# A change to a kernel

A Trainium2 kernel in Tile for eight cores. Each change is traced through the code before it is run; then its result is given, and at the end why.

## The inputs

From the reference program:

~~~python
kernel_name = 'mk_adj_resnorm_d1_adj_r2_9131c3'
_drawn_inputs = setup_float32
def setup_float32(seed: int=0):
    np.random.seed(seed)
    _w = jnp.asarray
    def _rec_inputs():
        import jax
        import jax.numpy as jnp
        _gk = jax.random.key(0)
        x = -0.0005963 + 1.001 * jax.random.normal(jax.random.fold_in(_gk, 1), (2048, 256), jnp.float32)
        _a = jax.random.bernoulli(jax.random.fold_in(_gk, 2), 0.00390625, (2048, 2048))
        _af = _a.astype(jnp.float32)
        adj = _af
        return (x, adj)
    x, adj = _rec_inputs()
    def _L0_gnn_setup():
        import jax, jax.numpy as jnp
        import numpy as np
        N = 3072
        D_IN = 256
        D_OUT = 256
        DENSITY = 0.005
        key = jax.random.key(0)
        ks = jax.random.split(key, 12)
        x = jax.random.normal(ks[0], (N, D_IN), dtype=jnp.float32)
        adj_a = (jax.random.uniform(ks[1], (N, N)) < DENSITY).astype(jnp.float32)
        adj_b = (jax.random.uniform(ks[2], (N, N)) < DENSITY).astype(jnp.float32)
        W_sa = jax.random.normal(ks[3], (D_IN, D_OUT), dtype=jnp.float32) * (1.414 / np.sqrt(D_IN + D_OUT))
        a_sa = jax.random.normal(ks[4], (1, 2 * D_OUT), dtype=jnp.float32) * (1.414 / np.sqrt(1 + 2 * D_OUT))
        stdv = 1.0 / np.sqrt(D_OUT)
        W_gcnb = jax.random.uniform(ks[5], (D_IN, D_OUT), minval=-stdv, maxval=stdv, dtype=jnp.float32)
        b_gcnb = jax.random.uniform(ks[6], (D_OUT,), minval=-stdv, maxval=stdv, dtype=jnp.float32)
        s = 1.0 / np.sqrt(2 * D_IN)
        Wa = jax.random.uniform(ks[7], (1, 2 * D_IN), minval=-s, maxval=s, dtype=jnp.float32)
        ba = jax.random.uniform(ks[8], (1,), minval=-s, maxval=s, dtype=jnp.float32)
        Wb = jax.random.uniform(ks[9], (1, 2 * D_IN), minval=-s, maxval=s, dtype=jnp.float32)
        bb = jax.random.uniform(ks[10], (1,), minval=-s, maxval=s, dtype=jnp.float32)
        return {'x': x, 'adj_a': adj_a, 'adj_b': adj_b, 'W_sa': W_sa, 'a_sa': a_sa, 'W_gcnb': W_gcnb, 'b_gcnb': b_gcnb, 'Wa': Wa, 'ba': ba, 'Wb': Wb, 'bb': bb}
    _L0_gnn_all = _L0_gnn_setup()
    _L0_gnn_in = {k: v for k, v in _L0_gnn_all.items() if k in ('W_sa', 'a_sa', 'W_gcnb', 'b_gcnb', 'Wa', 'ba', 'Wb', 'bb')}
    del _L0_gnn_all
    return {'x': x, 'adj': adj, 'L0_gnn_W_sa': _L0_gnn_in['W_sa'], 'L0_gnn_a_sa': _L0_gnn_in['a_sa'], 'L0_gnn_W_gcnb': _L0_gnn_in['W_gcnb'], 'L0_gnn_b_gcnb': _L0_gnn_in['b_gcnb'], 'L0_gnn_Wa': _L0_gnn_in['Wa'], 'L0_gnn_ba': _L0_gnn_in['ba'], 'L0_gnn_Wb': _L0_gnn_in['Wb'], 'L0_gnn_bb': _L0_gnn_in['bb']}
def setup_float32(seed=0):
    import zlib
    import numpy as np
    out = dict(_drawn_inputs(seed))
    spreads = {}
    factors = {'L0_gnn_a_sa': 2.762, 'L0_gnn_b_gcnb': 8.0, 'L0_gnn_Wa': 2.769}
    for name, (base, spread) in spreads.items():
        noise = np.random.default_rng([zlib.crc32(name.encode()), seed]).standard_normal(out[name].shape)
        drawn = base * np.exp(spread * noise) if base else spread * noise
        out[name] = jnp.asarray(drawn.astype(out[name].dtype))
    for name, factor in factors.items():
        out[name] = (out[name] * factor).astype(out[name].dtype)
    return out
def setup_inputs():
    return {k: jnp.asarray(v).astype(jnp.bfloat16) for k, v in setup_float32(0).items()}
~~~

## The kernel

This version passes the check below.

~~~python
import concourse.bass as bass
import concourse.tile as tile
from concourse import mybir
from concourse.libnrt import PhysicalAddress, get_dma_mask_from_physical, logical_to_physical_core_id
from concourse.masks import make_identity
F32 = mybir.dt.float32
BF = mybir.dt.bfloat16
ALU = mybir.AluOpType
ACTF = mybir.ActivationFunctionType
ENG = mybir.EngineType
GROUPS = [list(range(8))]
GS = 264
HS = 258
def input_shard_spec():
    return {
        "adj": (("core_a", "core_b", "hbm"), None),
        "x": (("core_a", "core_b", "hbm"), None),
    }
def kernel(tc, ins, outs):
    nc = tc.nc
    x, adj = ins["x"], ins["adj"]
    W, a = ins["L0_gnn_W_sa"], ins["L0_gnn_a_sa"]
    Wg, bg = ins["L0_gnn_W_gcnb"], ins["L0_gnn_b_gcnb"]
    Wa, ba, Wb, bb = ins["L0_gnn_Wa"], ins["L0_gnn_ba"], ins["L0_gnn_Wb"], ins["L0_gnn_bb"]
    out = outs[0]
    with (
        tc.sbuf_pool(name="const", bufs=1) as cp,
        tc.sbuf_pool(name="work", bufs=2) as wp,
        tc.psum_pool(name="ps_tr", bufs=2) as ptr,
        tc.psum_pool(name="ps_acc", bufs=1) as pacc,
        tc.manual_schedule(engines={ENG.PE, ENG.SP, ENG.Activation, ENG.DVE, ENG.Pool}),
    ):
        xo = cp.tile([128, 2, 256], BF, name="xo")
        W_sb = cp.tile([128, 2, 256], BF, name="W_sb")
        Wg_sb = cp.tile([128, 2, 256], BF, name="Wg_sb")
        adj_sb = [cp.tile([128, 2, 1024], BF, name=f"adj{t}") for t in range(2)]
        a_row = cp.tile([1, 512], BF, name="a_row")
        wrow = cp.tile([8, 128], BF, name="wrow")
        brow = cp.tile([1, 258], BF, name="brow")
        adj_v = adj.rearrange("(p t) (g j) -> t p g j", t=2, g=2)
        nc.sync.dma_start(out=xo[:], in_=x.rearrange("(p t) d -> p t d", t=2))
        nc.scalar.dma_start(out=a_row[:], in_=a[:, :])
        nc.sync.dma_start(out=W_sb[:], in_=W.rearrange("(k p) o -> p k o", p=128))
        nc.sync.dma_start(out=Wg_sb[:], in_=Wg.rearrange("(k p) o -> p k o", p=128))
        nc.sync.dma_start(out=adj_sb[0][:, 0], in_=adj_v[0][:, 0])
        for l, w in enumerate((Wa, Wb)):
            nc.sync.dma_start(out=wrow[4 * l : 4 * l + 4, :], in_=w.rearrange("o (h f) -> (o h) f", h=4))
        nc.sync.dma_start(out=adj_sb[0][:, 1], in_=adj_v[0][:, 1])
        nc.sync.dma_start(out=adj_sb[1][:], in_=adj_v[1])
        nc.sync.dma_start(out=brow[:, 0:256], in_=bg.rearrange("(o f) -> o f", o=1))
        nc.sync.dma_start(out=brow[:, 256:257], in_=ba.rearrange("(o f) -> o f", o=1))
        nc.sync.dma_start(out=brow[:, 257:258], in_=bb.rearrange("(o f) -> o f", o=1))
        wu = cp.tile([128, 512], BF, name="wu")
        nc.vector.memset(wu[:], 0.0)
        ones = cp.tile([1, 128], BF, name="ones")
        nc.vector.memset(ones[:], 1.0)
        mhalf = cp.tile([128, 1], F32, name="mhalf")
        nc.vector.memset(mhalf[:], -0.5)
        ident = cp.tile([128, 128], BF, name="ident")
        make_identity(nc, ident[:])
        warm = cp.tile([128, 1], F32, name="warm")
        nc.scalar.activation(out=warm[:], in_=mhalf[:], func=ACTF.Exp)
        my_g = [cp.tile([128, GS], BF, name=f"my_g{t}") for t in range(2)]
        my_h = [cp.tile([128, HS], BF, name=f"my_h{t}") for t in range(2)]
        all_g = [cp.tile([128, 8, GS], BF, name=f"all_g{t}") for t in range(2)]
        all_h = [cp.tile([128, 8, HS], BF, name=f"all_h{t}") for t in range(2)]
        y_all = [cp.tile([128, 8, 256], BF, name=f"y_all{t}") for t in range(2)]
        for t in range(2):
            nc.vector.memset(my_g[t][:, 256:GS], 0.0)
            nc.vector.memset(my_h[t][:, 256:HS], 0.0)
        for t in range(2):
            nc.gpsimd.memset(y_all[t][:], 0.0)
        wu_ps = pacc.tile([128, 512], F32, name="tps")
        for _ in range(5):
            nc.tensor.matmul(wu_ps[:], lhsT=wu[:, 0:128], rhs=wu[:], start=True, stop=True)
        with tc.collective(
            replica_groups=GROUPS,
            shared_outs=[t[:] for t in (*all_g, *all_h, *y_all)],
            sems=6,
        ) as cc:
            def spread(sem, every, mine):
                inc = cc.remote_dma_broadcast_einops(every, mine, remote_sem=cc.sems[sem], repeat="R p d -> S p R d")
                cc.wait_inc(cc.sems[sem], inc, acquire=[every])
            def to_rank0(sem, every):
                for arm in tc.SwitchCoreId([ENG.Pool]):
                    rank = arm.logical % 8
                    chip = arm.logical - rank
                    def phys(lg):
                        return logical_to_physical_core_id(lg, arm.node_id_4, trn_type="TRN2")
                    root = phys(chip)
                    if rank:
                        pa = PhysicalAddress.from_phys(root, node_id=arm.node_id_4)
                        cc.remote_dma(
                            every[:, rank, :], every[:, 0, :], remote_sem=cc.sems[sem], pid=pa.pnc, routing_id=pa.rid,
                            dma_engine_mask=get_dma_mask_from_physical(arm.pa.phys, root))
                    else:
                        inc = sum(get_dma_mask_from_physical(phys(chip + r), root).bit_count() for r in range(1, 8))
                        cc.wait_inc(cc.sems[sem], inc, acquire=[every[:]])
            xoT_ps = ptr.tile([128, 2, 2, 128], BF, name="aT_ps")
            xoT = cp.tile([128, 2, 2, 128], BF, name="xoT")
            for k in range(2):
                for t in range(2):
                    nc.tensor.transpose(xoT_ps[:, k, t, :], xo[:, t, k * 128 : (k + 1) * 128], ident[:])
            nc.scalar.copy(out=xoT[:, 0], in_=xoT_ps[:, 0])
            nc.vector.tensor_copy(out=xoT[:, 1], in_=xoT_ps[:, 1])
            aB = pacc.tile([128, 512], F32, name="misc")
            nc.tensor.matmul(aB[:], lhsT=ones[:], rhs=a_row[:], start=True, stop=True)
            w32 = cp.tile([128, 2, 2], F32, name="w32")
            junk = [cp.tile([128, 256], F32, name=f"junk{k}") for k in range(2)]
            def fold_a(l):
                for k in range(2):
                    nc.vector.scalar_tensor_tensor(
                        out=junk[k][:], in0=W_sb[:, k, :], scalar=1.0, in1=aB[:, l * 256 : (l + 1) * 256],
                        op0=ALU.mult, op1=ALU.mult, accum_out=w32[:, k, l : l + 1],
                    )
            fold_a(1)
            wr = cp.tile([128, 2, 1], BF, name="wr")
            nc.vector.tensor_copy(out=wr[:], in_=w32[:, :, 1:2])
            G = [pacc.tile([128, 260], F32, name=f"G{t}") for t in range(2)]
            U = [pacc.tile([128, 260], F32, name=f"U{t}") for t in range(2)]
            def own(ps, c, t, cols, first):
                n = cols.shape[-1]
                for k in range(2):
                    nc.tensor.matmul(ps[:, c : c + n], lhsT=xoT[:, k, t, :], rhs=cols[:, k, :],
                                     start=(first and k == 0), stop=(k == 1), skip_group_check=True)
            for t in range(2):
                own(U[t], 0, t, W_sb, True)
            for t in range(2):
                own(G[t], 0, t, Wg_sb, True)
            nc.scalar.copy(out=my_g[0][:, 0:256], in_=G[0][:, 0:256])
            for t in range(2):
                own(U[t], 256, t, wr, False)
            q = cp.tile([128, 2], F32, name="q")
            for t in range(2):
                nc.scalar.activation(out=q[:, t : t + 1], in_=U[t][:, 256:257], func=ACTF.Exp, scale=-0.01)
                hi = my_g[0][:, 260 + 2 * t : 261 + 2 * t]
                nc.vector.tensor_scalar(out=hi, in0=U[t][:, 256:257], scalar1=-0.99, scalar2=None, op0=ALU.mult)
                nc.vector.scalar_tensor_tensor(out=my_g[0][:, 261 + 2 * t : 262 + 2 * t], in0=U[t][:, 256:257],
                                               scalar=-0.99, in1=hi, op0=ALU.mult, op1=ALU.subtract)
            wT = pacc.tile([128, 2, 2, 2], BF, name="tps")
            cols = cp.tile([128, 2, 2, 2], BF, name="cols")
            nc.tensor.transpose(wT[:].rearrange("p l h k -> p (l h k)"), wrow[:], ident[0:8, 0:8])
            nc.vector.tensor_copy(out=cols[:].rearrange("p h k l -> p l h k"), in_=wT[:])
            for t in range(2):
                own(G[t], 256, t, cols[:, 0], False)
                nc.vector.tensor_copy(out=my_g[t][:, 256:258], in_=G[t][:, 256:258])
            spread(0, all_g[0][:], my_g[0][:])
            nc.vector.tensor_copy(out=my_g[1][:, 0:256], in_=G[1][:, 0:256])
            spread(1, all_g[1][:], my_g[1][:])
            nc.scalar.activation(out=my_h[0][:, 0:256], in_=U[0][:, 0:256], func=ACTF.Copy, scale=q[:, 0:1])
            nc.vector.tensor_copy(out=my_h[0][:, 256:257], in_=q[:, 0:1])
            spread(2, all_h[0][:], my_h[0][:])
            nc.vector.tensor_scalar(out=my_h[1][:, 0:256], in0=U[1][:, 0:256], scalar1=q[:, 1:2],
                                    scalar2=None, op0=ALU.mult)
            nc.vector.tensor_copy(out=my_h[1][:, 256:257], in_=q[:, 1:2])
            spread(3, all_h[1][:], my_h[1][:])
            aT = [[cp.tile([128, 4, 2, 128], BF, name=f"aT{b}{g}") for g in range(2)] for b in range(2)]
            E1 = [[cp.tile([128, 4, 2, 128], BF, name=f"E{b}{g}") for g in range(2)] for b in range(2)]
            eT = [[cp.tile([128, 4, 2, 128], BF, name=f"eT{b}{g}") for g in range(2)] for b in range(2)]
            def transposes(t, g):
                ps = ptr.tile([128, 2, 4, 128], BF, name="aT_ps")
                for b in range(2):
                    for r in range(4):
                        nc.tensor.transpose(
                            ps[:, b, r, :],
                            adj_sb[t][:, g, r * 256 : (r + 1) * 256].rearrange("p (q b) -> p b q", b=2)[:, b, :],
                            ident[:])
                nc.scalar.copy(out=aT[0][g][:, :, t, :], in_=ps[:, 0])
                nc.vector.tensor_copy(out=aT[1][g][:, :, t, :], in_=ps[:, 1])
            transposes(0, 0)
            fold_a(0)
            wlB = cp.tile([128, 2, 128], BF, name="wlB")
            nc.vector.tensor_copy(out=wlB[:], in_=w32[:, :, 0:1].to_broadcast([128, 2, 128]))
            transposes(0, 1)
            slB = pacc.tile([128, 260], F32, name="misc")
            for k in range(2):
                nc.tensor.matmul(slB[:, 0:256], lhsT=wlB[:, k], rhs=xoT[:, k].rearrange("p t i -> p (t i)"),
                                 start=(k == 0), stop=(k == 1), skip_group_check=True)
            for t in range(2):
                own(slB, 256 + t, t, wlB[:, :, 0:1], False)
            el = cp.tile([128, 2], F32, name="el")
            nc.scalar.activation(out=el[:], in_=slB[:, 256:258], func=ACTF.Exp, scale=0.01)
            eps = cp.tile([128, 2], F32, name="eps")
            nc.vector.tensor_scalar(out=eps[:], in0=el[:], scalar1=1e-5, scalar2=None, op0=ALU.mult)
            transposes(1, 0)
            transposes(1, 1)
            nb = cp.tile([128, 8, 2], F32, name="nb")
            parts = all_g[0][:, :, 260:264].rearrange("p r (b l) -> p l r b", l=2)
            nc.vector.tensor_tensor(out=nb[:], in0=parts[:, 0], in1=parts[:, 1], op=ALU.add)
            def weights(b, g):
                for r4 in range(4):
                    nc.scalar.activation(out=E1[b][g][:, r4].rearrange("p t i -> p (t i)"), in_=slB[:, 0:256],
                                         func=ACTF.Exp, scale=-0.99, bias=nb[:, g * 4 + r4, b : b + 1])
                nc.vector.scalar_tensor_tensor(out=eT[b][g][:], in0=aT[b][g][:], scalar=0.0, in1=E1[b][g][:],
                                               op0=ALU.not_equal, op1=ALU.min)
            Gs = [pacc.tile([128, 260], F32, name=f"G{t}") for t in range(2)]
            Us = [pacc.tile([128, 260], F32, name=f"U{t}") for t in range(2)]
            def mm(ps, w, v, n, t, b, g, first, last):
                for r4 in range(4):
                    nc.tensor.matmul(ps[:, 0:n], lhsT=w[b][g][:, r4, t, :], rhs=v[b][:, g * 4 + r4, 0:n],
                                     start=(first and r4 == 0), stop=(last and r4 == 3), skip_group_check=True)
            att = cp.tile([128, 2, 2], F32, name="att")
            iatt = cp.tile([128, 2, 2], F32, name="iatt")
            zg = [cp.tile([128, 256], F32, name=f"zg{t}") for t in range(2)]
            def gate():
                for t in range(2):
                    own(Gs[t], 256, t, cols[:, 1], False)
                    nc.tensor.matmul(Gs[t][:, 0:258], lhsT=ones[:], rhs=brow[:], start=False, stop=True, skip_group_check=True)
                    nc.scalar.activation(out=att[:, t], in_=Gs[t][:, 256:258], func=ACTF.Tanh, scale=0.5)
                nc.vector.tensor_scalar(out=att[:], in0=att[:], scalar1=0.5, scalar2=0.5, op0=ALU.mult, op1=ALU.add)
                nc.vector.tensor_scalar(out=iatt[:, 1], in0=att[:, :, 0], scalar1=1e-30, scalar2=None, op0=ALU.max)
                nc.vector.reciprocal(out=iatt[:, 0], in_=iatt[:, 1])
                nc.vector.tensor_tensor(out=iatt[:, 1], in0=iatt[:, 0], in1=eps[:], op=ALU.mult)
            hs = [slice(h * 128, (h + 1) * 128) for h in range(2)]
            z = [cp.tile([128, 256], F32, name=f"z{t}") for t in range(2)]
            th = [cp.tile([128, 256], F32, name=f"th{t}") for t in range(2)]
            y = [cp.tile([128, 256], F32, name=f"y{t}") for t in range(2)]
            rstd = [cp.tile([128, 1], F32, name=f"rstd{t}") for t in range(2)]
            mv = [cp.tile([128, 2], F32, name=f"mv{t}") for t in range(2)]
            def combine(t):
                den = wp.tile([128, 1], F32, name="den")
                nc.vector.tensor_scalar(out=den[:], in0=Us[t][:, 256:257], scalar1=iatt[:, 0, t : t + 1],
                                        scalar2=iatt[:, 1, t : t + 1], op0=ALU.mult, op1=ALU.add)
                c = wp.tile([128, 1], F32, name="c")
                nc.vector.reciprocal(out=c[:], in_=den[:])
                for s in hs:
                    nc.vector.scalar_tensor_tensor(out=z[t][:, s], in0=Us[t][:, s], scalar=c[:], in1=zg[t][:, s],
                                                   op0=ALU.mult, op1=ALU.add)
                    nc.scalar.activation(out=th[t][:, s], in_=z[t][:, s], func=ACTF.Tanh, scale=0.5)
            def moments(t):
                st = wp.tile([128, 2, 6], F32, name="st")
                for h, s in enumerate(hs):
                    nc.vector.scalar_tensor_tensor(out=y[t][:, s], in0=th[t][:, s], scalar=0.5, in1=xo[:, t, s],
                                                   op0=ALU.mult, op1=ALU.add)
                    nc.vector.bn_stats(out=st[:, h, :], in_=y[t][:, s])
                nc.vector.bn_aggr(out=mv[t][:], in_=st[:])
                ve = wp.tile([128, 1], F32, name="ve")
                nc.vector.tensor_scalar(out=ve[:], in0=mv[t][:, 1:2], scalar1=1e-5, scalar2=None, op0=ALU.add)
                nc.gpsimd.tensor_tensor(out=rstd[t][:], in0=ve[:], in1=mhalf[:], op=ALU.pow)
            def emit(t):
                nc.vector.tensor_scalar(out=y_all[t][:, 0, :], in0=y[t][:], scalar1=mv[t][:, 0:1], scalar2=rstd[t][:],
                                        op0=ALU.subtract, op1=ALU.mult)
                to_rank0(4 + t, y_all[t])
                nc.sync.dma_start(out=out.rearrange("(r p t) d -> t p r d", r=8, t=2)[t], in_=y_all[t][:])
            weights(0, 0)
            weights(0, 1)
            for b in range(2):
                for g in range(2):
                    for t in range(2):
                        mm(Gs[t], aT, all_g, 258, t, b, g, b == 0 and g == 0, False)
            weights(1, 0)
            gate()
            weights(1, 1)
            for t in range(2):
                nc.scalar.activation(out=zg[t][:], in_=Gs[t][:, 0:256], func=ACTF.Copy, scale=att[:, t, 1:2])
            for g in range(2):
                for t in range(2):
                    mm(Us[t], eT, all_h, 257, t, 0, g, g == 0, False)
            for t in range(2):
                for g in range(2):
                    mm(Us[t], eT, all_h, 257, t, 1, g, False, g == 1)
            combine(0)
            moments(0)
            combine(1)
            emit(0)
            moments(1)
            emit(1)
~~~

## The check

Each version is built for the chip and then run in the instruction-level simulator with its race detector on. The run must end, and the outputs must be finite and agree with the reference within bounds. A version can fail by a data race, a semaphore race, a deadlock, NaN or inf, wrong values, a read of memory that it has not written, or a refusal by the build. The simulator fills memory that was never written with NaN and refuses most reads of bytes that still belong to an earlier tile. Tile gives a tile its slot at its first write; tiles of one tag take their slots in the order in which the code first writes them, while other ready work may be reordered; a deadlock over slots is found when the kernel is built.

## Change 1, to the kernel above

~~~diff
--- before.py
+++ after.py
@@ -33,55 +33,56 @@
         xo = cp.tile([128, 2, 256], BF, name="xo")
         W_sb = cp.tile([128, 2, 256], BF, name="W_sb")
         Wg_sb = cp.tile([128, 2, 256], BF, name="Wg_sb")
-        adj_sb = [cp.tile([128, 2, 1024], BF, name=f"adj{t}") for t in range(2)]
+        adj_sb = [[cp.tile([128, 1024], BF, name=f"adj{t}{g}") for g in range(2)] for t in range(2)]
         a_row = cp.tile([1, 512], BF, name="a_row")
         wrow = cp.tile([8, 128], BF, name="wrow")
         brow = cp.tile([1, 258], BF, name="brow")
-        adj_v = adj.rearrange("(p t) (g j) -> t p g j", t=2, g=2)
+        adj_v = adj.rearrange("(p t) (g j) -> t g p j", t=2, g=2)
+        for l, w in enumerate((Wa, Wb)):
+            nc.gpsimd.dma_start(out=wrow[4 * l : 4 * l + 4, :], in_=w.rearrange("o (h f) -> (o h) f", h=4))
         nc.sync.dma_start(out=xo[:], in_=x.rearrange("(p t) d -> p t d", t=2))
         nc.scalar.dma_start(out=a_row[:], in_=a[:, :])
         nc.sync.dma_start(out=W_sb[:], in_=W.rearrange("(k p) o -> p k o", p=128))
         nc.sync.dma_start(out=Wg_sb[:], in_=Wg.rearrange("(k p) o -> p k o", p=128))
-        nc.sync.dma_start(out=adj_sb[0][:, 0], in_=adj_v[0][:, 0])
-        for l, w in enumerate((Wa, Wb)):
-            nc.sync.dma_start(out=wrow[4 * l : 4 * l + 4, :], in_=w.rearrange("o (h f) -> (o h) f", h=4))
-        nc.sync.dma_start(out=adj_sb[0][:, 1], in_=adj_v[0][:, 1])
-        nc.sync.dma_start(out=adj_sb[1][:], in_=adj_v[1])
+        for t, g in ((0, 0), (0, 1), (1, 0)):
+            nc.sync.dma_start(out=adj_sb[t][g][:], in_=adj_v[t, g])
         nc.sync.dma_start(out=brow[:, 0:256], in_=bg.rearrange("(o f) -> o f", o=1))
         nc.sync.dma_start(out=brow[:, 256:257], in_=ba.rearrange("(o f) -> o f", o=1))
         nc.sync.dma_start(out=brow[:, 257:258], in_=bb.rearrange("(o f) -> o f", o=1))
-        wu = cp.tile([128, 512], BF, name="wu")
+        nc.sync.dma_start(out=adj_sb[1][1][:], in_=adj_v[1, 1])
+        wu = cp.tile([128, 128], BF, name="wu")
         nc.vector.memset(wu[:], 0.0)
+        mhalf = cp.tile([128, 1], F32, name="mhalf")
+        nc.vector.memset(mhalf[:], -0.5)
         ones = cp.tile([1, 128], BF, name="ones")
         nc.vector.memset(ones[:], 1.0)
-        mhalf = cp.tile([128, 1], F32, name="mhalf")
-        nc.vector.memset(mhalf[:], -0.5)
         ident = cp.tile([128, 128], BF, name="ident")
         make_identity(nc, ident[:])
         warm = cp.tile([128, 1], F32, name="warm")
         nc.scalar.activation(out=warm[:], in_=mhalf[:], func=ACTF.Exp)
-        my_g = [cp.tile([128, GS], BF, name=f"my_g{t}") for t in range(2)]
-        my_h = [cp.tile([128, HS], BF, name=f"my_h{t}") for t in range(2)]
+        my_g = cp.tile([128, 2, GS], BF, name="my_g")
+        my_h = cp.tile([128, 2, HS], BF, name="my_h")
         all_g = [cp.tile([128, 8, GS], BF, name=f"all_g{t}") for t in range(2)]
         all_h = [cp.tile([128, 8, HS], BF, name=f"all_h{t}") for t in range(2)]
-        y_all = [cp.tile([128, 8, 256], BF, name=f"y_all{t}") for t in range(2)]
+        y_all = [[cp.tile([128, 4, 256], BF, name=f"y_all{t}{h}") for h in range(2)] for t in range(2)]
+        nc.vector.memset(my_g[:, :, 256:GS], 0.0)
+        nc.vector.memset(my_h[:, :, 256:HS], 0.0)
         for t in range(2):
-            nc.vector.memset(my_g[t][:, 256:GS], 0.0)
-            nc.vector.memset(my_h[t][:, 256:HS], 0.0)
-        for t in range(2):
-            nc.gpsimd.memset(y_all[t][:], 0.0)
-        wu_ps = pacc.tile([128, 512], F32, name="tps")
-        for _ in range(5):
-            nc.tensor.matmul(wu_ps[:], lhsT=wu[:, 0:128], rhs=wu[:], start=True, stop=True)
+            for h in range(2):
+                nc.vector.memset(y_all[t][h][:], 0.0)
+        wu_ps = pacc.tile([128, 128], F32, name="tps")
+        for _ in range(18):
+            nc.tensor.matmul(wu_ps[:], lhsT=wu[:], rhs=wu[:], start=True, stop=True)
         with tc.collective(
             replica_groups=GROUPS,
-            shared_outs=[t[:] for t in (*all_g, *all_h, *y_all)],
-            sems=6,
+            shared_outs=[t[:] for t in (*all_g, *all_h, *y_all[0], *y_all[1])],
+            sems=8,
         ) as cc:
             def spread(sem, every, mine):
                 inc = cc.remote_dma_broadcast_einops(every, mine, remote_sem=cc.sems[sem], repeat="R p d -> S p R d")
                 cc.wait_inc(cc.sems[sem], inc, acquire=[every])
-            def to_rank0(sem, every):
+            def to_rank0(t):
+                mine = y_all[t][0][:, 0, :]
                 for arm in tc.SwitchCoreId([ENG.Pool]):
                     rank = arm.logical % 8
                     chip = arm.logical - rank
@@ -91,20 +92,21 @@
                     if rank:
                         pa = PhysicalAddress.from_phys(root, node_id=arm.node_id_4)
                         cc.remote_dma(
-                            every[:, rank, :], every[:, 0, :], remote_sem=cc.sems[sem], pid=pa.pnc, routing_id=pa.rid,
-                            dma_engine_mask=get_dma_mask_from_physical(arm.pa.phys, root))
+                            y_all[t][rank // 4][:, rank % 4, :], mine, remote_sem=cc.sems[4 + 2 * t + rank // 4],
+                            pid=pa.pnc, routing_id=pa.rid, dma_engine_mask=get_dma_mask_from_physical(arm.pa.phys, root))
                     else:
-                        inc = sum(get_dma_mask_from_physical(phys(chip + r), root).bit_count() for r in range(1, 8))
-                        cc.wait_inc(cc.sems[sem], inc, acquire=[every[:]])
+                        for h, senders in enumerate((range(1, 4), range(4, 8))):
+                            inc = sum(get_dma_mask_from_physical(phys(chip + r), root).bit_count() for r in senders)
+                            cc.wait_inc(cc.sems[4 + 2 * t + h], inc, acquire=[y_all[t][h][:]])
+            aB = pacc.tile([128, 512], F32, name="misc")
             xoT_ps = ptr.tile([128, 2, 2, 128], BF, name="aT_ps")
             xoT = cp.tile([128, 2, 2, 128], BF, name="xoT")
             for k in range(2):
                 for t in range(2):
                     nc.tensor.transpose(xoT_ps[:, k, t, :], xo[:, t, k * 128 : (k + 1) * 128], ident[:])
+            nc.tensor.matmul(aB[:], lhsT=ones[:], rhs=a_row[:], start=True, stop=True)
             nc.scalar.copy(out=xoT[:, 0], in_=xoT_ps[:, 0])
             nc.vector.tensor_copy(out=xoT[:, 1], in_=xoT_ps[:, 1])
-            aB = pacc.tile([128, 512], F32, name="misc")
-            nc.tensor.matmul(aB[:], lhsT=ones[:], rhs=a_row[:], start=True, stop=True)
             w32 = cp.tile([128, 2, 2], F32, name="w32")
             junk = [cp.tile([128, 256], F32, name=f"junk{k}") for k in range(2)]
             def fold_a(l):
@@ -114,79 +116,74 @@
                         op0=ALU.mult, op1=ALU.mult, accum_out=w32[:, k, l : l + 1],
                     )
             fold_a(1)
-            wr = cp.tile([128, 2, 1], BF, name="wr")
-            nc.vector.tensor_copy(out=wr[:], in_=w32[:, :, 1:2])
+            cols = cp.tile([128, 2, 2, 3], BF, name="cols")
+            nc.vector.tensor_copy(out=cols[:, 0, :, 2:3], in_=w32[:, :, 1:2])
             G = [pacc.tile([128, 260], F32, name=f"G{t}") for t in range(2)]
             U = [pacc.tile([128, 260], F32, name=f"U{t}") for t in range(2)]
-            def own(ps, c, t, cols, first):
-                n = cols.shape[-1]
+            def own(ps, t, cols, first=True):
                 for k in range(2):
-                    nc.tensor.matmul(ps[:, c : c + n], lhsT=xoT[:, k, t, :], rhs=cols[:, k, :],
+                    nc.tensor.matmul(ps, lhsT=xoT[:, k, t, :], rhs=cols[:, k, :],
                                      start=(first and k == 0), stop=(k == 1), skip_group_check=True)
             for t in range(2):
-                own(U[t], 0, t, W_sb, True)
-            for t in range(2):
-                own(G[t], 0, t, Wg_sb, True)
-            nc.scalar.copy(out=my_g[0][:, 0:256], in_=G[0][:, 0:256])
-            for t in range(2):
-                own(U[t], 256, t, wr, False)
-            q = cp.tile([128, 2], F32, name="q")
-            for t in range(2):
-                nc.scalar.activation(out=q[:, t : t + 1], in_=U[t][:, 256:257], func=ACTF.Exp, scale=-0.01)
-                hi = my_g[0][:, 260 + 2 * t : 261 + 2 * t]
-                nc.vector.tensor_scalar(out=hi, in0=U[t][:, 256:257], scalar1=-0.99, scalar2=None, op0=ALU.mult)
-                nc.vector.scalar_tensor_tensor(out=my_g[0][:, 261 + 2 * t : 262 + 2 * t], in0=U[t][:, 256:257],
-                                               scalar=-0.99, in1=hi, op0=ALU.mult, op1=ALU.subtract)
+                own(U[t][:, 0:256], t, W_sb)
+            for t in range(2):
+                own(G[t][:, 0:256], t, Wg_sb)
+            nc.scalar.copy(out=my_g[:, 0, 0:256], in_=G[0][:, 0:256])
             wT = pacc.tile([128, 2, 2, 2], BF, name="tps")
-            cols = cp.tile([128, 2, 2, 2], BF, name="cols")
             nc.tensor.transpose(wT[:].rearrange("p l h k -> p (l h k)"), wrow[:], ident[0:8, 0:8])
-            nc.vector.tensor_copy(out=cols[:].rearrange("p h k l -> p l h k"), in_=wT[:])
-            for t in range(2):
-                own(G[t], 256, t, cols[:, 0], False)
-                nc.vector.tensor_copy(out=my_g[t][:, 256:258], in_=G[t][:, 256:258])
-            spread(0, all_g[0][:], my_g[0][:])
-            nc.vector.tensor_copy(out=my_g[1][:, 0:256], in_=G[1][:, 0:256])
-            spread(1, all_g[1][:], my_g[1][:])
-            nc.scalar.activation(out=my_h[0][:, 0:256], in_=U[0][:, 0:256], func=ACTF.Copy, scale=q[:, 0:1])
-            nc.vector.tensor_copy(out=my_h[0][:, 256:257], in_=q[:, 0:1])
-            spread(2, all_h[0][:], my_h[0][:])
-            nc.vector.tensor_scalar(out=my_h[1][:, 0:256], in0=U[1][:, 0:256], scalar1=q[:, 1:2],
-                                    scalar2=None, op0=ALU.mult)
-            nc.vector.tensor_copy(out=my_h[1][:, 256:257], in_=q[:, 1:2])
-            spread(3, all_h[1][:], my_h[1][:])
+            nc.vector.tensor_copy(out=cols[:, :, :, 0:2].rearrange("p h k l -> p l h k"), in_=wT[:])
+            rows = ptr.tile([128, 2, 3], F32, name="aT_ps")
+            for t in range(2):
+                own(rows[:, t], t, cols[:, 0], first=(t == 0))
+            q = cp.tile([128, 2, 1], F32, name="q")
+            nc.scalar.activation(out=q[:], in_=rows[:, :, 2:3], func=ACTF.Exp, scale=-0.01)
+            parts = my_g[:, 0, 260:264].rearrange("p (b l) -> p l b", l=2)
+            sr = rows[:, :, 2:3].rearrange("p t o -> p (t o)")
+            nc.vector.tensor_scalar(out=parts[:, 0], in0=sr, scalar1=-0.99, scalar2=None, op0=ALU.mult)
+            nc.vector.tensor_copy(out=my_g[:, :, 256:258], in_=rows[:, :, 0:2])
+            nc.vector.scalar_tensor_tensor(out=parts[:, 1], in0=sr, scalar=-0.99, in1=parts[:, 0],
+                                           op0=ALU.mult, op1=ALU.subtract)
+            spread(0, all_g[0][:], my_g[:, 0])
+            nc.vector.tensor_copy(out=my_g[:, 1, 0:256], in_=G[1][:, 0:256])
+            spread(1, all_g[1][:], my_g[:, 1])
             aT = [[cp.tile([128, 4, 2, 128], BF, name=f"aT{b}{g}") for g in range(2)] for b in range(2)]
             E1 = [[cp.tile([128, 4, 2, 128], BF, name=f"E{b}{g}") for g in range(2)] for b in range(2)]
             eT = [[cp.tile([128, 4, 2, 128], BF, name=f"eT{b}{g}") for g in range(2)] for b in range(2)]
-            def transposes(t, g):
+            def transposes(t, g, copy0):
                 ps = ptr.tile([128, 2, 4, 128], BF, name="aT_ps")
                 for b in range(2):
                     for r in range(4):
                         nc.tensor.transpose(
                             ps[:, b, r, :],
-                            adj_sb[t][:, g, r * 256 : (r + 1) * 256].rearrange("p (q b) -> p b q", b=2)[:, b, :],
+                            adj_sb[t][g][:, r * 256 : (r + 1) * 256].rearrange("p (q b) -> p b q", b=2)[:, b, :],
                             ident[:])
-                nc.scalar.copy(out=aT[0][g][:, :, t, :], in_=ps[:, 0])
+                copy0(out=aT[0][g][:, :, t, :], in_=ps[:, 0])
                 nc.vector.tensor_copy(out=aT[1][g][:, :, t, :], in_=ps[:, 1])
-            transposes(0, 0)
             fold_a(0)
             wlB = cp.tile([128, 2, 128], BF, name="wlB")
             nc.vector.tensor_copy(out=wlB[:], in_=w32[:, :, 0:1].to_broadcast([128, 2, 128]))
-            transposes(0, 1)
+            transposes(0, 0, nc.scalar.copy)
             slB = pacc.tile([128, 260], F32, name="misc")
             for k in range(2):
                 nc.tensor.matmul(slB[:, 0:256], lhsT=wlB[:, k], rhs=xoT[:, k].rearrange("p t i -> p (t i)"),
                                  start=(k == 0), stop=(k == 1), skip_group_check=True)
             for t in range(2):
-                own(slB, 256 + t, t, wlB[:, :, 0:1], False)
+                own(slB[:, 256 + t : 257 + t], t, wlB[:, :, 0:1], False)
+            transposes(0, 1, nc.scalar.copy)
+            nc.scalar.activation(out=my_h[:, 0, 0:256], in_=U[0][:, 0:256], func=ACTF.Copy, scale=q[:, 0])
+            nc.vector.tensor_copy(out=my_h[:, :, 256:257], in_=q[:])
+            spread(2, all_h[0][:], my_h[:, 0])
+            nc.vector.tensor_scalar(out=my_h[:, 1, 0:256], in0=U[1][:, 0:256], scalar1=q[:, 1],
+                                    scalar2=None, op0=ALU.mult)
+            spread(3, all_h[1][:], my_h[:, 1])
             el = cp.tile([128, 2], F32, name="el")
             nc.scalar.activation(out=el[:], in_=slB[:, 256:258], func=ACTF.Exp, scale=0.01)
+            transposes(1, 0, nc.scalar.copy)
             eps = cp.tile([128, 2], F32, name="eps")
             nc.vector.tensor_scalar(out=eps[:], in0=el[:], scalar1=1e-5, scalar2=None, op0=ALU.mult)
-            transposes(1, 0)
-            transposes(1, 1)
             nb = cp.tile([128, 8, 2], F32, name="nb")
-            parts = all_g[0][:, :, 260:264].rearrange("p r (b l) -> p l r b", l=2)
-            nc.vector.tensor_tensor(out=nb[:], in0=parts[:, 0], in1=parts[:, 1], op=ALU.add)
+            every = all_g[0][:, :, 260:264].rearrange("p r (b l) -> p l r b", l=2)
+            nc.vector.tensor_tensor(out=nb[:], in0=every[:, 0], in1=every[:, 1], op=ALU.add)
             def weights(b, g):
                 for r4 in range(4):
                     nc.scalar.activation(out=E1[b][g][:, r4].rearrange("p t i -> p (t i)"), in_=slB[:, 0:256],
@@ -195,73 +192,83 @@
                                                op0=ALU.not_equal, op1=ALU.min)
             Gs = [pacc.tile([128, 260], F32, name=f"G{t}") for t in range(2)]
             Us = [pacc.tile([128, 260], F32, name=f"U{t}") for t in range(2)]
-            def mm(ps, w, v, n, t, b, g, first, last):
+            begun = set()
+            def mm(ps, w, v, n, t, b, g, last=False):
                 for r4 in range(4):
-                    nc.tensor.matmul(ps[:, 0:n], lhsT=w[b][g][:, r4, t, :], rhs=v[b][:, g * 4 + r4, 0:n],
-                                     start=(first and r4 == 0), stop=(last and r4 == 3), skip_group_check=True)
+                    nc.tensor.matmul(ps[t][:, 0:n], lhsT=w[b][g][:, r4, t, :], rhs=v[b][:, g * 4 + r4, 0:n],
+                                     start=(id(ps), t) not in begun, stop=(last and r4 == 3), skip_group_check=True)
+                    begun.add((id(ps), t))
+            def agg(t, b, g):
+                mm(Gs, aT, all_g, 258, t, b, g)
+            def attend(t, b, g, last=False):
+                mm(Us, eT, all_h, 257, t, b, g, last)
             att = cp.tile([128, 2, 2], F32, name="att")
             iatt = cp.tile([128, 2, 2], F32, name="iatt")
             zg = [cp.tile([128, 256], F32, name=f"zg{t}") for t in range(2)]
             def gate():
                 for t in range(2):
-                    own(Gs[t], 256, t, cols[:, 1], False)
+                    own(Gs[t][:, 256:258], t, cols[:, 1, :, 0:2], False)
                     nc.tensor.matmul(Gs[t][:, 0:258], lhsT=ones[:], rhs=brow[:], start=False, stop=True, skip_group_check=True)
                     nc.scalar.activation(out=att[:, t], in_=Gs[t][:, 256:258], func=ACTF.Tanh, scale=0.5)
                 nc.vector.tensor_scalar(out=att[:], in0=att[:], scalar1=0.5, scalar2=0.5, op0=ALU.mult, op1=ALU.add)
                 nc.vector.tensor_scalar(out=iatt[:, 1], in0=att[:, :, 0], scalar1=1e-30, scalar2=None, op0=ALU.max)
                 nc.vector.reciprocal(out=iatt[:, 0], in_=iatt[:, 1])
                 nc.vector.tensor_tensor(out=iatt[:, 1], in0=iatt[:, 0], in1=eps[:], op=ALU.mult)
-            hs = [slice(h * 128, (h + 1) * 128) for h in range(2)]
             z = [cp.tile([128, 256], F32, name=f"z{t}") for t in range(2)]
             th = [cp.tile([128, 256], F32, name=f"th{t}") for t in range(2)]
             y = [cp.tile([128, 256], F32, name=f"y{t}") for t in range(2)]
-            rstd = [cp.tile([128, 1], F32, name=f"rstd{t}") for t in range(2)]
-            mv = [cp.tile([128, 2], F32, name=f"mv{t}") for t in range(2)]
-            def combine(t):
+            def finish(t):
                 den = wp.tile([128, 1], F32, name="den")
                 nc.vector.tensor_scalar(out=den[:], in0=Us[t][:, 256:257], scalar1=iatt[:, 0, t : t + 1],
                                         scalar2=iatt[:, 1, t : t + 1], op0=ALU.mult, op1=ALU.add)
                 c = wp.tile([128, 1], F32, name="c")
                 nc.vector.reciprocal(out=c[:], in_=den[:])
+                st = wp.tile([128, 2, 6], F32, name="st")
+                hs = [slice(h * 128, (h + 1) * 128) for h in range(2)]
                 for s in hs:
                     nc.vector.scalar_tensor_tensor(out=z[t][:, s], in0=Us[t][:, s], scalar=c[:], in1=zg[t][:, s],
                                                    op0=ALU.mult, op1=ALU.add)
                     nc.scalar.activation(out=th[t][:, s], in_=z[t][:, s], func=ACTF.Tanh, scale=0.5)
-            def moments(t):
-                st = wp.tile([128, 2, 6], F32, name="st")
-                for h, s in enumerate(hs):
+                for s in hs:
                     nc.vector.scalar_tensor_tensor(out=y[t][:, s], in0=th[t][:, s], scalar=0.5, in1=xo[:, t, s],
                                                    op0=ALU.mult, op1=ALU.add)
+                for h, s in enumerate(hs):
                     nc.vector.bn_stats(out=st[:, h, :], in_=y[t][:, s])
-                nc.vector.bn_aggr(out=mv[t][:], in_=st[:])
+                mv = wp.tile([128, 2], F32, name="mv")
+                nc.vector.bn_aggr(out=mv[:], in_=st[:])
                 ve = wp.tile([128, 1], F32, name="ve")
-                nc.vector.tensor_scalar(out=ve[:], in0=mv[t][:, 1:2], scalar1=1e-5, scalar2=None, op0=ALU.add)
-                nc.gpsimd.tensor_tensor(out=rstd[t][:], in0=ve[:], in1=mhalf[:], op=ALU.pow)
-            def emit(t):
-                nc.vector.tensor_scalar(out=y_all[t][:, 0, :], in0=y[t][:], scalar1=mv[t][:, 0:1], scalar2=rstd[t][:],
+                nc.vector.tensor_scalar(out=ve[:], in0=mv[:, 1:2], scalar1=1e-5, scalar2=None, op0=ALU.add)
+                rstd = wp.tile([128, 1], F32, name="rstd")
+                nc.gpsimd.tensor_tensor(out=rstd[:], in0=ve[:], in1=mhalf[:], op=ALU.pow)
+                nc.gpsimd.tensor_scalar(out=y_all[t][0][:, 0, :], in0=y[t][:], scalar1=mv[:, 0:1], scalar2=rstd[:],
                                         op0=ALU.subtract, op1=ALU.mult)
-                to_rank0(4 + t, y_all[t])
-                nc.sync.dma_start(out=out.rearrange("(r p t) d -> t p r d", r=8, t=2)[t], in_=y_all[t][:])
+                to_rank0(t)
+                ov = out.rearrange("(h r p t) d -> t h p r d", h=2, r=4, t=2)
+                for h in range(2):
+                    nc.sync.dma_start(out=ov[t, h], in_=y_all[t][h][:])
             weights(0, 0)
+            agg(0, 0, 0)
+            agg(0, 0, 1)
+            agg(1, 0, 0)
+            transposes(1, 1, nc.vector.tensor_copy)
             weights(0, 1)
-            for b in range(2):
-                for g in range(2):
-                    for t in range(2):
-                        mm(Gs[t], aT, all_g, 258, t, b, g, b == 0 and g == 0, False)
+            agg(0, 1, 0)
+            agg(0, 1, 1)
+            agg(1, 1, 0)
+            agg(1, 0, 1)
+            agg(1, 1, 1)
             weights(1, 0)
             gate()
             weights(1, 1)
             for t in range(2):
                 nc.scalar.activation(out=zg[t][:], in_=Gs[t][:, 0:256], func=ACTF.Copy, scale=att[:, t, 1:2])
-            for g in range(2):
-                for t in range(2):
-                    mm(Us[t], eT, all_h, 257, t, 0, g, g == 0, False)
-            for t in range(2):
-                for g in range(2):
-                    mm(Us[t], eT, all_h, 257, t, 1, g, False, g == 1)
-            combine(0)
-            moments(0)
-            combine(1)
-            emit(0)
-            moments(1)
-            emit(1)
+            attend(0, 0, 0)
+            attend(0, 0, 1)
+            attend(1, 0, 0)
+            attend(0, 1, 0)
+            attend(0, 1, 1, True)
+            attend(1, 0, 1)
+            attend(1, 1, 0)
+            attend(1, 1, 1, True)
+            finish(0)
+            finish(1)
~~~

### Trace

1. Hunks in order.
 - `adj_sb` becomes four [128,1024] tiles, `adj_v` is indexed `[t, g]`, and the `wrow` loads move to the Pool queue.
 - `wu` shrinks, with 18 warm-up matmuls of [128,128].
 - `my_g` and `my_h` become single tiles with a t dimension. `y_all` becomes four tiles, cleared by VectorE.
 - `sems=8`. `to_rank0` uses `4 + 2 * t + rank // 4`.
 - `aB` is written after the xo transposes. `cols` gains a third column and `wr` goes.
 - `own` takes a slice. `rows` joins the tag `aT_ps`, and `q` and `parts` change shape.
 - The `my_h` work moves after `transposes(0, 1)`, and `transposes(1, 1)` moves after three `agg` calls.
 - `mm` gets `begun`. `finish` replaces `combine`, `moments` and `emit`, with the final scaling on GpSimd.

2. Inputs. `adj` row p*2+t, column g*1024+j maps to `adj_v[t, g]`, shape [128,1024]. The loads cover (0,0), (0,1), (1,0) and later (1,1), so all four are written. `transposes` slices `r*256` up to 1024, within the tile. `wrow` rows 0..3 and 4..7 come from Wa and Wb, 128 values each, as before. A plain copy from the Pool queue is legal.

3. PSUM space. `aT_ps` tiles are at most 2*4*128*2 = 2048 bytes, so two banks. `tps`, `misc`, G0, G1, U0 and U1 take six more. Eight in all.

4. Can the slots of `aT_ps` block each other? First writes run: `xoT_ps` (slot 0), `rows` (1), (0,0) in 0, (0,1) in 1, (1,0) in 0, (1,1) in 1. (0,1) needs the readers of `rows`: the Exp into `q`, the `tensor_scalar`, the `tensor_copy` and the `scalar_tensor_tensor`. All four are written before `transposes(0, 1)` and need nothing later on the PE. (1,1) needs the two copies of (0,1), which stand before `my_h`. `misc`: `slB` waits for `fold_a(0)`, which is written above it and reads `aB`. `tps`: `wT` waits only for warm-up matmuls. No cycle.

5. Accumulation in `rows`. t=0, k=0 starts on columns 0..2; k=1 adds. t=1 passes `first=False` on columns 3..5. Does it add to stale data? The Trainium skill's PSUM page states that a starting matmul clears the written bits of the whole 2 KiB bank over its quadrants, so t=1, k=0 overwrites and k=1 adds. No later start falls in that bank before its readers, so the six columns hold.

6. `cols` bytes. `cols[:, 0, :, 2:3]` comes from `w32[:, :, 1:2]`; `cols[:, :, :, 0:2]` comes from `wT`. `own(rows[:, t], t, cols[:, 0], ...)` reads three columns at h=0, all written. `gate` reads `cols[:, 1, :, 0:2]`; the unwritten `cols[:, 1, :, 2]` is read nowhere. Not an unwritten read.

7. The split bias. `parts[:, 0]` is columns 260 and 262, `parts[:, 1]` 261 and 263; before, hi sat at 260+2t and lo at 261+2t. `sr` is `rows[:, :, 2:3]` flattened over a size-one dimension: two elements of step 3, which an access pattern can express. Whether the builder folds a size-one dimension over a stepped one is not shown by the printed lines. The second instruction has one PSUM input, `sr`, and one in SBUF, so the one-PSUM-input rule is kept.

8. Broadcast sources. `spread(0)` sends `my_g[:, 0]`: columns 0:256 from ScalarE, 256:258 from `rows`, 258:260 zeroed, 260:264 from `parts`. `my_g[:, 1]` has 0:256 from `G[1]`, 256:258 from `rows`, the rest zero. The later write of `my_g[:, 1, 0:256]` misses the bytes that send 0 is reading. `my_h` has 0:256, the q column and zero at 257. Both q columns are written before send 2. `scale=q[:, 0]` is [128,1].

9. Could the later sends 2 and 3 wait on another core's progress in a ring? `my_h` needs `U`, `q` and local copies; `nb`, the first consumer of `all_g`, stands after `spread(3`. Each core issues its sends without needing any `all_h`. No ring.

10. Order on the engines. `agg(0,0,1)` uses the t=0 half of `aT[0][1]` from (0,1). `agg(1,0,0)` uses the t=1 half of `aT[0][0]` from (1,0). `agg(1,0,1)` and `weights(0, 1)` need (1,1), written before both. `weights(0, 0)` needs (0,0) and (1,0). PE reaches (1,1) after the three `agg` calls, which wait for `all_g[0]` only; VectorE's copies wait for that PE work after finishing `nb`, on which those `agg` calls do not depend. It closes.

11. Starts in `mm`. First trip (Gs, 0): r4=0 starts and the pair enters `begun`, so r4=1..3 add. (Gs, 1) starts at `agg(1,0,0)`. Us likewise; `Gs` and `Us` stay alive, so the ids differ. Each t sees b,g = 00, 01, 10, 11 once: Gs t=1 in order 00, 10, 01, 11, Us t=1 in order 00, 01, 10, 11. `gate` adds onto 256:258, already written by n=258. The old `G` and `U` readers all precede the first write of `Gs` and `Us`.

12. `to_rank0`. Rank 1 writes `y_all[t][0][:, 1]` on semaphore 4+2t; rank 4 writes `y_all[t][1][:, 0]` on 5+2t; rank 7 slot 3 there. Root sums bits for 1..3 and 4..7 on the matching semaphores, indices 4..7 of 8. Does any wait count another half's increments? Each semaphore has one group, one total and one wait. Root's own slot 0 is not a remote destination. The VectorE clear precedes the collective; the inside of the collective's entry is not printed, but the tiles are in `shared_outs`.

13. `finish`. GpSimd's `tensor_scalar` reads `y`, `mv` and `rstd` in SBUF and writes bf16 SBUF, with no PSUM operand. The Pool-to-Pool read of `rstd` stays in the same partitions and is a tracked dependency. `ov[t, h]` row is (4h+r)*256 + 2p + t, the rank layout used before. Work tags appear twice with `bufs=2`. On rank 0, Pool waits in `to_rank0(0)` before `finish(1)`; the senders need nothing from rank 0 there.

14. Weighing. No slot cycle, stale accumulation, shared count or unwritten read was found. The riskiest new access is t=1 in `rows`, closed by `own(rows[:, t], t, cols[:, 0], first=(t == 0))`. What remains open is the fold of `sr` and the unprinted collective entry. The forecast is a pass.

Verdict before the run: it passes the check (chance of passing: 87 in 100).

### Result

The version passed the check.

## Why change 1 passed

A near version read memory that it had not written, or went out of bounds:

~~~text
concourse.bass_interp.WorkerFailure: Worker process crashed during simulation: 1 (exit code 1), 2 (exit code 1), 3 (exit code 1), 4 (exit code 1), 5 (exit code 1), 6 (exit code 1), 7 (exit code 1), 8 (exit code 1)
Worker 1 raised RuntimeError: Attempt to read data for sbuf tensor aT01_231 (id: 38) accessed memory that's partially uninitialized
(The other workers' errors are in this exception's `raised`, and on stderr.)
~~~

From that version to this one:

~~~diff
--- before.py
+++ after.py
@@ -248,13 +248,14 @@
                     nc.sync.dma_start(out=ov[t, h], in_=y_all[t][h][:])
             weights(0, 0)
-            weights(0, 1)
             agg(0, 0, 0)
             agg(0, 0, 1)
             agg(1, 0, 0)
             transposes(1, 1, nc.vector.tensor_copy)
+            weights(0, 1)
+            agg(0, 1, 0)
+            agg(0, 1, 1)
+            agg(1, 1, 0)
             agg(1, 0, 1)
-            for t in range(2):
-                for g in range(2):
-                    agg(t, 1, g)
+            agg(1, 1, 1)
             weights(1, 0)
             gate()
~~~

The easiest break is the move of `transposes(1, 1, nc.vector.tensor_copy)` behind the first `agg` calls. Each `transposes` call fills only one half of each tile it writes: `copy0(out=aT[0][g][:, :, t, :], in_=ps[:, 0])`. `weights(0, 1)` reads both halves, through `in0=aT[b][g][:]`. Its read is therefore sound only once `transposes(0, 1, ...)` and `transposes(1, 1, ...)` are both written above it. In this version the second stands directly before `weights(0, 1)`.

The near version has `weights(0, 1)` straight after `weights(0, 0)`, with the t=1 half of `aT[0][1]` still to come. Its message names `aT01`, which is b=0, g=1 of `name=f"aT{b}{g}"`, as "partially uninitialized". The message does not name the reader. It can only be that `scalar_tensor_tensor`, since `agg(0, 0, 1)` takes only `[:, r4, t, :]` with t=0, already written, and `agg(1, 0, 1)` follows the transposes there too.

The deciding rule comes from the code and the message: a dependency reaches back only to writes already issued in program order, so a read placed above its writer gets unwritten bytes. The other moved `agg` calls only reorder sums into banks that are already begun.

On a chip. No chip run of this version is shown, and a pass in the simulator leaves that open.

The trace in hindsight. The forecast was right, and step 10 decided it: "`agg(1,0,1)` and `weights(0, 1)` need (1,1), written before both".

Two steps hold false words. Step 10 says the three `agg` calls "wait for `all_g[0]` only"; they also read `aT[0][0]` and `aT[0][1]`, and their first writes into `Gs` wait for the readers of `G`. None of these needs `transposes(1, 1, ...)`, so the conclusion stands. Step 13 says "Pool waits in `to_rank0(0)` before `finish(1)`"; `cc.wait_inc` by default only declares a count and holds no engine, so Pool does not wait there, while later accesses to the acquired `y_all` tiles do.

The pass settles, for the checker, the doubts left in steps 7, 12 and 14: the fold of `sr` and the unprinted collective entry.

To carry over. When a transpose that fills one half of a tile is moved later in a kernel, list each reader of the whole tile and check that every half's writer stands above it in program order.
